# A change to a kernel

A Trainium2 kernel in Tile for eight cores. Each change is traced through the code before it is run; then its result is given, and at the end why.

## The inputs

From the reference program:

~~~python
kernel_name = 'mk_rec_standalone_d1_rec_r8_47feda'
_drawn_inputs = setup_float32
def setup_float32(seed: int=0):
    np.random.seed(seed)
    _w = jnp.asarray
    def _rec_inputs():
        import jax
        import jax.numpy as jnp
        _rk = jax.random.key(0)
        r_x = jax.random.bernoulli(jax.random.fold_in(_rk, 1), 0.0003262, (512, 12288)).astype(jnp.float32)
        return r_x
    r_x = _rec_inputs()
    def _L0_rec_setup():
        import jax, jax.numpy as jnp
        import numpy as np
        B = 256
        IN_DIM = 12288
        H1 = 256
        H2 = 32
        key = jax.random.key(0)
        ks = jax.random.split(key, 7)
        x = (jax.random.uniform(ks[0], (B, IN_DIM), dtype=jnp.float32) < 32.0 / IN_DIM).astype(jnp.float32)
        s1 = 1.0 / np.sqrt(IN_DIM)
        s2 = 1.0 / np.sqrt(H1)
        s3 = 1.0 / np.sqrt(H2)
        return {'x': x, 'W1': jax.random.normal(ks[1], (H1, IN_DIM), dtype=jnp.float32) * s1, 'b1': jax.random.normal(ks[2], (H1,), dtype=jnp.float32) * s1, 'W2': jax.random.normal(ks[3], (H2, H1), dtype=jnp.float32) * s2, 'b2': jax.random.normal(ks[4], (H2,), dtype=jnp.float32) * s2, 'Wout': jax.random.normal(ks[5], (1, H2), dtype=jnp.float32) * s3, 'bout': jax.random.normal(ks[6], (1,), dtype=jnp.float32) * s3}
    _L0_rec_all = _L0_rec_setup()
    _L0_rec_in = {k: v for k, v in _L0_rec_all.items() if k in ('W1', 'b1', 'W2', 'b2', 'Wout', 'bout')}
    del _L0_rec_all
    return {'r_x': r_x, 'L0_rec_W1': _L0_rec_in['W1'], 'L0_rec_b1': _L0_rec_in['b1'], 'L0_rec_W2': _L0_rec_in['W2'], 'L0_rec_b2': _L0_rec_in['b2'], 'L0_rec_Wout': _L0_rec_in['Wout'], 'L0_rec_bout': _L0_rec_in['bout']}
def setup_float32(seed=0):
    import zlib
    import numpy as np
    out = dict(_drawn_inputs(seed))
    spreads = {}
    factors = {'L0_rec_b1': 4.287}
    for name, (base, spread) in spreads.items():
        noise = np.random.default_rng([zlib.crc32(name.encode()), seed]).standard_normal(out[name].shape)
        drawn = base * np.exp(spread * noise) if base else spread * noise
        out[name] = jnp.asarray(drawn.astype(out[name].dtype))
    for name, factor in factors.items():
        out[name] = (out[name] * factor).astype(out[name].dtype)
    return out
def setup_inputs():
    return {k: jnp.asarray(v).astype(jnp.bfloat16) for k, v in setup_float32(0).items()}
~~~

## The kernel

This version passes the check below.

~~~python
from concourse import mybir
import concourse.bass as bass
BF = mybir.dt.bfloat16
F32 = mybir.dt.float32
ACT = mybir.ActivationFunctionType
ALU = mybir.AluOpType
AXL = ("core_a", "core_b", "hbm")
G = [list(range(8))]
def input_shard_spec():
    return {"r_x": (None, AXL), "L0_rec_W1": (None, AXL)}
def kernel(tc, ins, outs):
    nc = tc.nc
    x, w1 = ins["r_x"], ins["L0_rec_W1"]
    b1, w2, b2 = ins["L0_rec_b1"], ins["L0_rec_W2"], ins["L0_rec_b2"]
    wo, bo = ins["L0_rec_Wout"], ins["L0_rec_bout"]
    out = outs[0]
    KS = x.shape[1]
    KG = KS // 4
    NC = KG // 64
    with tc.sbuf_pool(name="sb", bufs=1) as sb, tc.psum_pool(name="mp", bufs=1) as mp, tc.psum_pool(name="ap", bufs=2) as ap:
        ident = sb.tile([128, 128], BF, name="ident")
        nc.gpsimd.memset(ident[:], 1.0)
        nc.gpsimd.affine_select(out=ident[:], in_=ident[:], compare_op=ALU.is_equal,
                                fill=0.0, base=0, pattern=[[-1, 128]], channel_multiplier=1)
        wn = [sb.tile([128, 4, KG], BF, name=f"wn{i}") for i in range(2)]
        xn = [sb.tile([128, 4, KG], BF, name=f"xn{i}") for i in range(4)]
        eng = [nc.sync, nc.scalar, nc.gpsimd]
        cnt = [0]
        def load(dst, src):
            for g in range(4):
                e = eng[cnt[0] % 3]
                cnt[0] += 1
                e.dma_start(out=dst[32 * g:32 * (g + 1), :, :],
                            in_=src[:, KG * g:KG * (g + 1)].rearrange("(q j) k -> j q k", j=32))
        load(wn[0], w1[0:128, :])
        load(xn[0], x[0:128, :])
        load(wn[1], w1[128:256, :])
        for i in range(1, 4):
            load(xn[i], x[128 * i:128 * (i + 1), :])
        w2s = sb.tile([32, 256], BF, name="w2s")
        nc.scalar.dma_start(out=w2s[:], in_=w2[:, :])
        b1b = sb.tile([128, 2], BF, name="b1b")
        nc.sync.dma_start(out=b1b[:], in_=b1[:].rearrange("(h p) -> p h", p=128))
        b2b = sb.tile([32, 1], BF, name="b2b")
        nc.scalar.dma_start(out=b2b[:], in_=b2[:].unsqueeze(1))
        wob = sb.tile([32, 1], BF, name="wob")
        nc.sync.dma_start(out=wob[:], in_=wo[:, :].rearrange("a p -> p a"))
        bob = sb.tile([1, 1], BF, name="bob")
        nc.scalar.dma_start(out=bob[:], in_=bo[:].unsqueeze(1))
        b1f = sb.tile([128, 2], F32, name="b1f")
        b2f = sb.tile([32, 1], F32, name="b2f")
        bof = sb.tile([1, 1], F32, name="bof")
        nc.gpsimd.tensor_copy(b1f[:], b1b[:])
        nc.gpsimd.tensor_copy(b2f[:], b2b[:])
        nc.gpsimd.tensor_copy(bof[:], bob[:])
        wt = [sb.tile([128, NC, 4, 32], F32, name=f"wt{i}") for i in range(2)]
        xt = [sb.tile([128, NC, 4, 32], F32, name=f"xt{i}") for i in range(4)]
        def transp(dst, src, parts=2):
            s = src[:].bitcast(F32).rearrange("p q (c i) -> p q c i", i=32)
            d = dst[:].rearrange("p c q j -> p q c j")
            st = NC // parts
            for c in range(0, NC, st):
                nc.vector.transpose(d[:, :, c:c + st, :], s[:, :, c:c + st, :])
        def view(t):
            return t[:].rearrange("p c q j -> p c (q j)").bitcast(BF).rearrange("p c (r e) -> p c r e", e=2)
        send = sb.tile([128, 8, 2, 64], BF, name="send")
        accs = {}
        def mm(b, h):
            if b not in accs:
                accs[b] = ap.tile([128, 2, 128], F32, name="acc")
            a, wv, xv = accs[b][:, h, :], view(wt[h]), view(xt[b])
            n = 0
            for c in range(NC):
                for e in range(2):
                    nc.tensor.matmul(a, wv[:, c, :, e], xv[:, c, :, e], start=(n == 0), stop=(n == 2 * NC - 1))
                    n += 1
            nc.scalar.copy(send[:, 2 * b:2 * b + 2, h, :], a.rearrange("p (s c) -> p s c", s=2))
        transp(wt[0], wn[0])
        transp(xt[0], xn[0])
        mm(0, 0)
        transp(wt[1], wn[1])
        mm(0, 1)
        for b in range(1, 4):
            transp(xt[b], xn[b])
            mm(b, 0)
            mm(b, 1)
        recv = sb.tile([128, 8, 128], BF, name="recv")
        with tc.collective(replica_groups=G, shared_outs=[recv[:]], sems=1) as cc:
            (s0,) = cc.sems
            inc = cc.remote_dma_broadcast_einops(recv[:], send[:].rearrange("p r h c -> p r (h c)"), remote_sem=s0,
                                                 rearrange="R p S c -> S p R c")
            cc.wait_inc(s0, inc, acquire=[recv[:]])
        w2t = sb.tile([128, 2, 32], BF, name="w2t")
        p2 = mp.tile([128, 2, 32], BF, name="p2")
        for h in range(2):
            nc.tensor.transpose(p2[:, h, :], w2s[:, 128 * h:128 * (h + 1)], ident[0:32, 0:32])
        nc.scalar.copy(w2t[:], p2[:])
        hs = mp.tile([128, 128], F32, name="hs")
        for r in range(8):
            nc.tensor.matmul(hs[:], ident[:], recv[:, r, :], start=(r == 0), stop=(r == 7))
        h1a = sb.tile([128, 64], BF, name="h1a")
        h1b = sb.tile([128, 64], BF, name="h1b")
        nc.vector.tensor_scalar(h1a[:], hs[:, 0:64], b1f[:, 0:1], 0.0, op0=ALU.add, op1=ALU.max)
        nc.scalar.activation(h1b[:], hs[:, 64:128], ACT.Relu, bias=b1f[:, 1:2])
        p3 = mp.tile([32, 64], F32, name="p3")
        nc.tensor.matmul(p3[:], w2t[:, 0, :], h1a[:], start=True, stop=False)
        nc.tensor.matmul(p3[:], w2t[:, 1, :], h1b[:], start=False, stop=True)
        h2 = sb.tile([32, 64], BF, name="h2")
        nc.vector.tensor_scalar(h2[:], p3[:], b2f[:], 0.0, op0=ALU.add, op1=ALU.max)
        p4 = mp.tile([1, 64], F32, name="p4")
        nc.tensor.matmul(p4[:], wob[:], h2[:], start=True, stop=True)
        y = sb.tile([1, 64], BF, name="y")
        nc.vector.tensor_scalar(y[:], p4[:], bof[:], None, op0=ALU.add)
        yall = sb.tile([1, 8, 64], BF, name="yall")
        with tc.collective(replica_groups=G, shared_outs=[yall[:]], sems=1) as cc:
            (s0,) = cc.sems
            inc = cc.remote_dma_broadcast_einops(yall[:], y[:], remote_sem=s0, repeat="R p f -> S p R f")
            cc.wait_inc(s0, inc, acquire=[yall[:]])
        nc.sync.dma_start(out=out[:, :].rearrange("(o n) c -> o (n c)", o=1), in_=yall[:].rearrange("p r f -> p (r f)"))
~~~

## The check

Each version is built for the chip and then run in the instruction-level simulator with its race detector on. The run must end, and the outputs must be finite and agree with the reference within bounds. A version can fail by a data race, a semaphore race, a deadlock, NaN or inf, wrong values, a read of memory that it has not written, or a refusal by the build. The simulator fills memory that was never written with NaN and refuses most reads of bytes that still belong to an earlier tile. Tile gives a tile its slot at its first write; tiles of one tag take their slots in the order in which the code first writes them, while other ready work may be reordered; a deadlock over slots is found when the kernel is built.

## Change 1, to the kernel above

~~~diff
--- before.py
+++ after.py
@@ -6,6 +6,8 @@
 ALU = mybir.AluOpType
 AXL = ("core_a", "core_b", "hbm")
 G = [list(range(8))]
+CH = [64, 128, 128, 128, 64]
+N_WARM = 10
 def input_shard_spec():
     return {"r_x": (None, AXL), "L0_rec_W1": (None, AXL)}
 def kernel(tc, ins, outs):
@@ -17,45 +19,52 @@
     KS = x.shape[1]
     KG = KS // 4
     NC = KG // 64
-    with tc.sbuf_pool(name="sb", bufs=1) as sb, tc.psum_pool(name="mp", bufs=1) as mp, tc.psum_pool(name="ap", bufs=2) as ap:
+    with tc.sbuf_pool(name="sb", bufs=1) as sb, tc.psum_pool(name="tp", bufs=2) as tp, \
+            tc.psum_pool(name="mp", bufs=1) as mp, tc.psum_pool(name="ap", bufs=3) as ap, tc.manual_schedule():
+        wn = sb.tile([128, 4, KG], BF, name="wn")
+        wb = sb.tile([128, KS], BF, name="wb")
+        xn = [sb.tile([128, n // 32, KG], BF, name=f"xn{i}") for i, n in enumerate(CH)]
+        def ld(e, dst, src, g):
+            e.dma_start(out=dst[32 * g:32 * (g + 1), :, :],
+                        in_=src[:, KG * g:KG * (g + 1)].rearrange("(q j) k -> j q k", j=32))
+        offs = [sum(CH[:i]) for i in range(len(CH))]
+        xsrc = [x[o:o + n, :] for o, n in zip(offs, CH)]
+        S, A, P = nc.sync, nc.scalar, nc.gpsimd
+        wa_src = w1[0:128, :]
+        ld(S, wn, wa_src, 0)
+        ld(A, wn, wa_src, 1)
+        ld(P, wn, wa_src, 2)
+        ld(S, wn, wa_src, 3)
+        A.dma_start(out=wb[:], in_=w1[128:256, :])
+        for i in range(len(CH)):
+            ld(P, xn[i], xsrc[i], 0)
+            ld(S, xn[i], xsrc[i], 1)
+            ld(A, xn[i], xsrc[i], 2)
+            ld((S, P)[i % 2], xn[i], xsrc[i], 3)
+        w2s = sb.tile([32, 256], BF, name="w2s")
+        S.dma_start(out=w2s[:], in_=w2[:, :])
+        b1b = sb.tile([128, 2], BF, name="b1b")
+        S.dma_start(out=b1b[:], in_=b1[:].rearrange("(h p) -> p h", p=128))
+        b2b = sb.tile([32, 1], BF, name="b2b")
+        S.dma_start(out=b2b[:], in_=b2[:].unsqueeze(1))
+        wob = sb.tile([32, 1], BF, name="wob")
+        S.dma_start(out=wob[:], in_=wo[:, :].rearrange("a p -> p a"))
+        bob = sb.tile([1, 1], BF, name="bob")
+        S.dma_start(out=bob[:], in_=bo[:].unsqueeze(1))
+        zer = sb.tile([128, 512], BF, name="zer")
+        nc.vector.memset(zer[:], 0.0)
+        warm = sb.tile([1, 1], F32, name="warm")
+        nc.scalar.copy(warm[:], zer[0:1, 0:1])
         ident = sb.tile([128, 128], BF, name="ident")
         nc.gpsimd.memset(ident[:], 1.0)
         nc.gpsimd.affine_select(out=ident[:], in_=ident[:], compare_op=ALU.is_equal,
                                 fill=0.0, base=0, pattern=[[-1, 128]], channel_multiplier=1)
-        wn = [sb.tile([128, 4, KG], BF, name=f"wn{i}") for i in range(2)]
-        xn = [sb.tile([128, 4, KG], BF, name=f"xn{i}") for i in range(4)]
-        eng = [nc.sync, nc.scalar, nc.gpsimd]
-        cnt = [0]
-        def load(dst, src):
-            for g in range(4):
-                e = eng[cnt[0] % 3]
-                cnt[0] += 1
-                e.dma_start(out=dst[32 * g:32 * (g + 1), :, :],
-                            in_=src[:, KG * g:KG * (g + 1)].rearrange("(q j) k -> j q k", j=32))
-        load(wn[0], w1[0:128, :])
-        load(xn[0], x[0:128, :])
-        load(wn[1], w1[128:256, :])
-        for i in range(1, 4):
-            load(xn[i], x[128 * i:128 * (i + 1), :])
-        w2s = sb.tile([32, 256], BF, name="w2s")
-        nc.scalar.dma_start(out=w2s[:], in_=w2[:, :])
-        b1b = sb.tile([128, 2], BF, name="b1b")
-        nc.sync.dma_start(out=b1b[:], in_=b1[:].rearrange("(h p) -> p h", p=128))
-        b2b = sb.tile([32, 1], BF, name="b2b")
-        nc.scalar.dma_start(out=b2b[:], in_=b2[:].unsqueeze(1))
-        wob = sb.tile([32, 1], BF, name="wob")
-        nc.sync.dma_start(out=wob[:], in_=wo[:, :].rearrange("a p -> p a"))
-        bob = sb.tile([1, 1], BF, name="bob")
-        nc.scalar.dma_start(out=bob[:], in_=bo[:].unsqueeze(1))
-        b1f = sb.tile([128, 2], F32, name="b1f")
-        b2f = sb.tile([32, 1], F32, name="b2f")
-        bof = sb.tile([1, 1], F32, name="bof")
-        nc.gpsimd.tensor_copy(b1f[:], b1b[:])
-        nc.gpsimd.tensor_copy(b2f[:], b2b[:])
-        nc.gpsimd.tensor_copy(bof[:], bob[:])
-        wt = [sb.tile([128, NC, 4, 32], F32, name=f"wt{i}") for i in range(2)]
-        xt = [sb.tile([128, NC, 4, 32], F32, name=f"xt{i}") for i in range(4)]
-        def transp(dst, src, parts=2):
+        hs = mp.tile([128, 512], F32, name="hs")
+        for i in range(N_WARM):
+            nc.tensor.matmul(hs[:], zer[:, 0:128], zer[:], start=True, stop=True)
+        wt = [sb.tile([128, NC, 4, 32], F32, name="wt0"), sb.tile([128, NC, 4, 32], F32, name="wt1")]
+        xt = [sb.tile([128, NC, n // 32, 32], F32, name=f"xt{i}") for i, n in enumerate(CH)]
+        def transp(dst, src, parts):
             s = src[:].bitcast(F32).rearrange("p q (c i) -> p q c i", i=32)
             d = dst[:].rearrange("p c q j -> p q c j")
             st = NC // parts
@@ -64,56 +73,61 @@
         def view(t):
             return t[:].rearrange("p c q j -> p c (q j)").bitcast(BF).rearrange("p c (r e) -> p c r e", e=2)
         send = sb.tile([128, 8, 2, 64], BF, name="send")
-        accs = {}
-        def mm(b, h):
-            if b not in accs:
-                accs[b] = ap.tile([128, 2, 128], F32, name="acc")
-            a, wv, xv = accs[b][:, h, :], view(wt[h]), view(xt[b])
-            n = 0
-            for c in range(NC):
+        transp(wt[0], wn, 2)
+        wbv = wb[:].rearrange("p (g c i e) -> p g c i e", g=4, i=32, e=2)
+        w1v = view(wt[1])
+        for c in range(0, NC, 3):
+            p = tp.tile([128, 3, 2, 128], BF, name="tps")
+            for j in range(3):
                 for e in range(2):
-                    nc.tensor.matmul(a, wv[:, c, :, e], xv[:, c, :, e], start=(n == 0), stop=(n == 2 * NC - 1))
-                    n += 1
-            nc.scalar.copy(send[:, 2 * b:2 * b + 2, h, :], a.rearrange("p (s c) -> p s c", s=2))
-        transp(wt[0], wn[0])
-        transp(xt[0], xn[0])
-        mm(0, 0)
-        transp(wt[1], wn[1])
-        mm(0, 1)
-        for b in range(1, 4):
-            transp(xt[b], xn[b])
-            mm(b, 0)
-            mm(b, 1)
+                    nc.tensor.transpose(p[:, j, e, :], wbv[:, :, c + j, :, e], ident[:])
+            nc.scalar.copy(w1v[:, c:c + 3, :, :].rearrange("p c r e -> p c e r"), p[:])
+        for i, n in enumerate(CH):
+            transp(xt[i], xn[i], 2)
+            a = ap.tile([128, 2, 128], F32, name="acc")
+            xv = view(xt[i])
+            o = offs[i]
+            for h in range(2):
+                wv = view(wt[h])
+                m = 0
+                for c in range(NC):
+                    for e in range(2):
+                        nc.tensor.matmul(a[:, h, 0:n], wv[:, c, :, e], xv[:, c, :, e], start=(m == 0), stop=(m == 2 * NC - 1))
+                        m += 1
+                nc.scalar.copy(send[:, o // 64:(o + n) // 64, h, :], a[:, h, 0:n].rearrange("p (s c) -> p s c", c=64))
         recv = sb.tile([128, 8, 128], BF, name="recv")
-        with tc.collective(replica_groups=G, shared_outs=[recv[:]], sems=1) as cc:
-            (s0,) = cc.sems
+        yall = sb.tile([1, 8, 64], BF, name="yall")
+        b1f = sb.tile([128, 2], F32, name="b1f")
+        b2f = sb.tile([32, 1], F32, name="b2f")
+        bof = sb.tile([1, 1], F32, name="bof")
+        nc.gpsimd.tensor_copy(b1f[:], b1b[:])
+        nc.gpsimd.tensor_copy(b2f[:], b2b[:])
+        nc.gpsimd.tensor_copy(bof[:], bob[:])
+        with tc.collective(replica_groups=G, shared_outs=[recv[:], yall[:]], sems=2) as cc:
+            s0, s1 = cc.sems
             inc = cc.remote_dma_broadcast_einops(recv[:], send[:].rearrange("p r h c -> p r (h c)"), remote_sem=s0,
                                                  rearrange="R p S c -> S p R c")
             cc.wait_inc(s0, inc, acquire=[recv[:]])
-        w2t = sb.tile([128, 2, 32], BF, name="w2t")
-        p2 = mp.tile([128, 2, 32], BF, name="p2")
-        for h in range(2):
-            nc.tensor.transpose(p2[:, h, :], w2s[:, 128 * h:128 * (h + 1)], ident[0:32, 0:32])
-        nc.scalar.copy(w2t[:], p2[:])
-        hs = mp.tile([128, 128], F32, name="hs")
-        for r in range(8):
-            nc.tensor.matmul(hs[:], ident[:], recv[:, r, :], start=(r == 0), stop=(r == 7))
-        h1a = sb.tile([128, 64], BF, name="h1a")
-        h1b = sb.tile([128, 64], BF, name="h1b")
-        nc.vector.tensor_scalar(h1a[:], hs[:, 0:64], b1f[:, 0:1], 0.0, op0=ALU.add, op1=ALU.max)
-        nc.scalar.activation(h1b[:], hs[:, 64:128], ACT.Relu, bias=b1f[:, 1:2])
-        p3 = mp.tile([32, 64], F32, name="p3")
-        nc.tensor.matmul(p3[:], w2t[:, 0, :], h1a[:], start=True, stop=False)
-        nc.tensor.matmul(p3[:], w2t[:, 1, :], h1b[:], start=False, stop=True)
-        h2 = sb.tile([32, 64], BF, name="h2")
-        nc.vector.tensor_scalar(h2[:], p3[:], b2f[:], 0.0, op0=ALU.add, op1=ALU.max)
-        p4 = mp.tile([1, 64], F32, name="p4")
-        nc.tensor.matmul(p4[:], wob[:], h2[:], start=True, stop=True)
-        y = sb.tile([1, 64], BF, name="y")
-        nc.vector.tensor_scalar(y[:], p4[:], bof[:], None, op0=ALU.add)
-        yall = sb.tile([1, 8, 64], BF, name="yall")
-        with tc.collective(replica_groups=G, shared_outs=[yall[:]], sems=1) as cc:
-            (s0,) = cc.sems
-            inc = cc.remote_dma_broadcast_einops(yall[:], y[:], remote_sem=s0, repeat="R p f -> S p R f")
-            cc.wait_inc(s0, inc, acquire=[yall[:]])
+            w2t = sb.tile([128, 2, 32], BF, name="w2t")
+            p2 = tp.tile([128, 2, 32], BF, name="tps")
+            for h in range(2):
+                nc.tensor.transpose(p2[:, h, :], w2s[:, 128 * h:128 * (h + 1)], ident[0:32, 0:32])
+            nc.scalar.copy(w2t[:], p2[:])
+            for r in range(8):
+                nc.tensor.matmul(hs[:, 0:128], ident[:], recv[:, r, :], start=(r == 0), stop=(r == 7))
+            h1a = sb.tile([128, 64], BF, name="h1a")
+            h1b = sb.tile([128, 64], BF, name="h1b")
+            nc.vector.tensor_scalar(h1a[:], hs[:, 0:64], b1f[:, 0:1], 0.0, op0=ALU.add, op1=ALU.max)
+            nc.scalar.activation(h1b[:], hs[:, 64:128], ACT.Relu, bias=b1f[:, 1:2])
+            p3 = mp.tile([32, 64], F32, name="p3")
+            nc.tensor.matmul(p3[:], w2t[:, 0, :], h1a[:], start=True, stop=False)
+            nc.tensor.matmul(p3[:], w2t[:, 1, :], h1b[:], start=False, stop=True)
+            h2 = sb.tile([32, 64], BF, name="h2")
+            nc.vector.tensor_scalar(h2[:], p3[:], b2f[:], 0.0, op0=ALU.add, op1=ALU.max)
+            p4 = mp.tile([1, 64], F32, name="p4")
+            nc.tensor.matmul(p4[:], wob[:], h2[:], start=True, stop=True)
+            y = sb.tile([1, 64], BF, name="y")
+            nc.vector.tensor_scalar(y[:], p4[:], bof[:], None, op0=ALU.add)
+            inc = cc.remote_dma_broadcast_einops(yall[:], y[:], remote_sem=s1, repeat="R p f -> S p R f")
+            cc.wait_inc(s1, inc, acquire=[yall[:]])
         nc.sync.dma_start(out=out[:, :].rearrange("(o n) c -> o (n c)", o=1), in_=yall[:].rearrange("p r f -> p (r f)"))
~~~

### Trace

1. Diff, hunk by hunk.
- Constants `CH = [64,128,128,128,64]` and `N_WARM = 10`.
- Pools: new PSUM pool `tp` (bufs=2), `ap` goes 2 to 3, `tc.manual_schedule()` is entered.
- Loads: `wn` is one tile, `wb` [128, KS] takes W1 rows 128:256 in natural layout, `xn` is five tiles cut by `CH`; the queues change.
- New `zer`, `warm`; ten matmuls write `hs`, now [128, 512].
- `xt` is five tiles; `wt[1]` is filled by TensorE transposes through tag `tps` and a ScalarE copy.
- Main loop: one `acc` per chunk, columns 0:n, copy into `send`.
- The two collectives become one, `shared_outs=[recv[:], yall[:]]`, `sems=2`, with the tail compute inside; `p2` takes tag `tps`; the bias casts move above it.

2. Sizes. Eight shards of 12288 give KS = 1536, KG = 384, NC = 6. PSUM by tag: `tps` is 3*2*128*2 = 1536 B, one bank, two slots; `hs` is 512*4 = 2048 B, exactly one bank; `p3` and `p4` take one each; `acc` is 1024 B, padded to a bank, three slots. The sum is 2 + 3 + 3 = 8 banks, and the Trainium skill's PSUM page gives 8 per partition. It fits with none spare. SBUF holds a few tens of KiB at most, so no sum is needed.

3. Chunk offsets: 0, 64, 192, 320, 448, ending at 512. First trip: `send[:, 0:1, h, :]`, source [128, 64] seen as [128, 1, 64]. Second: `send[:, 1:3]`, source [128, 2, 64]. Fourth: 5:7. Last: `send[:, 7:8]`. All eight row blocks and both h are written once before the broadcast reads `send`.

4. Do the narrow chunks load and transpose correctly? For n = 64, `xn` is [128, 2, 384]; `ld` writes 32 partitions per g, and its source `"(q j) k -> j q k"` gives [32, 2, 384]. Four calls g = 0..3 fill all partitions. `transp` sees 192 fp32 as 6*32, with st = 3, so c = 0 and c = 3 cover all six. The destination is [128, 6, 2, 32], rearranged to p q c j, matching [128, 2, 3, 32] pieces. `view` gives r = 64, so the moving operand has 64 columns against `a[:, h, 0:64]`. The shapes agree.

5. Does the new path for the second half of W1 produce the same layout as the first? In the block path, partition 32g+i of chunk c holds, for row r, the pair k = 384g + 64c + 2i + e. In the new path `"p (g c i e)"` with 4*6*32*2 = 1536 gives the same k. `wbv[:, :, c + j, :, e]` is [128, 4, 32]: flattened column 32g+i becomes output partition 32g+i, and source row p becomes output column. The ScalarE copy writes `w1v[:, c:c+3]` rearranged to p c e r from `p[:]` as p, j, e, r. Trip c = 0 fills chunks 0..2, trip c = 3 fills 3..5. Element order matches `xv`, so the contraction pairs equal k.

6. Are those transposes legal? Data in SBUF is bf16, the identity is bf16, the output is bf16 PSUM, and the Trainium skill states that transposes write the input dtype. Each output run is 128 unit-step elements beginning at a multiple of 256 B, which satisfies the two-slots-per-word warning. The input has two free dims, steps 384 and 2, totalling 128 columns. The Trainium skill does not say that a stationary operand must have one free dim; an operand is described as start address plus step/count pairs. A builder shape check on this is not visible and remains a small risk. The ScalarE read has partition plus three free dims, and so does its SBUF write.

7. Who fills `ident` before PE uses it? `nc.gpsimd.memset` and `affine_select` are written above the transposes, and Tile's tracking makes PE wait. `zer` is memset on VectorE before the matmuls and the `warm` copy. `wb` is written whole by one ScalarE-queue DMA.

8. Can the warm matmuls contaminate the result? Each has start=True on the `hs` bank and writes zeros to 512 columns. Later r = 0 on `hs[:, 0:128]` has start=True, which clears the bank's bits and overwrites; r = 1..7 add. Reads touch only columns 0:128. Same-engine PE writes land in issue order. Clean.

9. Two groups in one `acc` bank: h = 0 runs its 12 matmuls to stop before h = 1 starts. The second start clears bits, not data, and h = 0 never adds again. The ScalarE copy of h = 0 against PE writing h = 1 in the same bank is a collision candidate; both go through one tile, and same-bank accesses of two engines within a tensor are serialised by Tile. Likewise VectorE and ScalarE reading `hs` halves. Does `manual_schedule` drop that? Its name concerns order, and no explicit semaphore is written in its place; its inside is not printed.

10. Slots under code order. `tps`: trips c = 0 and c = 3 take the two slots, `p2` waits for the ScalarE copy of the first, which precedes it in ScalarE order. `acc`: chunk 3 waits for chunk 0's two copies, which need only PE work already issued. PE waits on VectorE for `xt[i]`, and for its transposes VectorE waits only on DMAs. ScalarE's first copy follows its DMA issues. No cycle is found.

11. The merged collective. s0 counts arrivals in `recv`, s1 arrivals in `yall`; each has its own returned `inc` and own `wait_inc`. A fast peer may send `yall` while this core is still busy: it raises s1 only, so it cannot satisfy the s0 wait. `yall` is in `shared_outs` at entry, has its own tag, and no other instruction writes it, so an early write hits nothing. A peer can send y only after its own s0 wait, within the same collective.

12. Order inside the block. `recv` is read by matmuls after `acquire=[recv[:]]`. `y` is written by VectorE in code before the second broadcast reads it. The output DMA reads `yall` after its acquire. `b1f`, `b2f`, `bof` are cast on GpSimd from SBUF tiles before the block, with loads `b1b`, `b2b`, `bob` above; `w2s` and `wob` are loaded as well. The open point is whether compute inside the block is still tracked; nothing printed says it is exempt.

13. Weighing: no certain fault was found. The riskiest new access is peers writing `yall` from the merged collective; it is closed by `shared_outs=[recv[:], yall[:]], sems=2` with separate waits. The remaining doubt is a builder refusal of the two-dim transpose input or of compute inside the collective. The forecast is a pass.

Verdict before the run: it passes the check (chance of passing: 83 in 100).

### Result

The version was refused by the build.

~~~text
AssertionError: matmul: the stationary operand (lhsT) lowers to [[1536, 128], [384, 4], [2, 32]], which must be a [K, M] pattern with exactly one free dimension (got 3 dims including the partition dim); slice or rearrange lhsT so its free dims merge (the compiler back end: "RHS AP can only have one free dimension")
~~~

## Trying a fix

Step 6 saw steps 384 and 2 in the transpose input and took them for a small risk; the build refuses them. The lhsT [[1536, 128], [384, 4], [2, 32]] is `wbv[:, :, c + j, :, e]`: 1536 is the row of `wb`, g steps 384, i steps 2. To merge, g would have to step 32*2 = 64. The change's natural load, `A.dma_start(out=wb[:], in_=w1[128:256, :])`, left each chunk's four g pieces 384 apart. This repair puts them side by side and keeps column 32g+i for k = 384g + 64c + 2i + e. The DMA can do this while loading, with TensorE's transposes and the ScalarE copy kept. The other stationary operands, from `zer`, `view`, `w2s`, `ident`, `w2t` and `wob`, have one free dimension already.

~~~diff
--- before.py
+++ after.py
@@ -23,5 +23,5 @@
             tc.psum_pool(name="mp", bufs=1) as mp, tc.psum_pool(name="ap", bufs=3) as ap, tc.manual_schedule():
         wn = sb.tile([128, 4, KG], BF, name="wn")
-        wb = sb.tile([128, KS], BF, name="wb")
+        wb = sb.tile([128, NC, 4, 64], BF, name="wb")
         xn = [sb.tile([128, n // 32, KG], BF, name=f"xn{i}") for i, n in enumerate(CH)]
         def ld(e, dst, src, g):
@@ -36,5 +36,7 @@
         ld(P, wn, wa_src, 2)
         ld(S, wn, wa_src, 3)
-        A.dma_start(out=wb[:], in_=w1[128:256, :])
+        for g in range(4):
+            A.dma_start(out=wb[:, :, g, :],
+                        in_=w1[128:256, KG * g:KG * (g + 1)].rearrange("p (c k) -> p c k", k=64))
         for i in range(len(CH)):
             ld(P, xn[i], xsrc[i], 0)
@@ -75,5 +77,5 @@
         send = sb.tile([128, 8, 2, 64], BF, name="send")
         transp(wt[0], wn, 2)
-        wbv = wb[:].rearrange("p (g c i e) -> p g c i e", g=4, i=32, e=2)
+        wbv = wb[:].rearrange("p c g k -> p c (g k)").rearrange("p c (r e) -> p c r e", e=2)
         w1v = view(wt[1])
         for c in range(0, NC, 3):
@@ -81,5 +83,5 @@
             for j in range(3):
                 for e in range(2):
-                    nc.tensor.transpose(p[:, j, e, :], wbv[:, :, c + j, :, e], ident[:])
+                    nc.tensor.transpose(p[:, j, e, :], wbv[:, c + j, :, e], ident[:])
             nc.scalar.copy(w1v[:, c:c + 3, :, :].rearrange("p c r e -> p c e r"), p[:])
         for i, n in enumerate(CH):
~~~

Each transpose now reads one free dimension, step 2 and count 128. Four DMAs of [128, 6, 64] fill all 1536 elements per partition of `wb`, so its space is unchanged and no element stays unwritten. Column 32g+i still carries k = 384g + 64c + 2i + e, so both operands pair. The added DMAs bring three-dimensional patterns of the rank already used by `ld`. A second refusal or race in the merged collective, hidden until now, is the larger risk; a pass is likely. Chance of passing: 79 in 100.

The patched version passed the check.

The run confirms that the regrouped `wb` is accepted and gives right values in the simulator, where alone the patched version ran. It cures the fault: four DMAs still feed the TensorE transposes and the ScalarE copy. It gives up the single natural-layout load, whose rows were 3072 B, for runs of 128 B. An on-chip copy of `wb` into a grouped tile would be another place to mend.

## Why change 1 failed

The rule that decides the case comes from the message: a stationary operand has exactly one free dimension. The Trainium skill gives a transpose as `out = in.T @ identity` and a matmul as `lhsT.T @ rhs`, which makes the slice of `wb` that operand. Before the change both halves of W1 went through `nc.vector.transpose`, and TensorE read them only as `wv[:, c, :, e]`, whose free dims merge.

On a chip. The build refuses this version, so no program exists and nothing reaches a chip.

The trace in hindsight. Step 6 reached the place and let it go. It wrote "The input has two free dims, steps 384 and 2, totalling 128 columns", and step 13 left it as a "remaining doubt".

The general start-address-plus-pairs layout was taken as enough for the stationary side. The printed code offered a comparison: `wv[:, c, :, e]`, `w2s[:, 128 * h:128 * (h + 1)]`, `w2t[:, 0, :]`, `wob[:]` and `ident[:]` all have one free dim. The slice of `wbv` was the only stationary operand whose dims could not merge.

The conclusion of step 11 stands. `cc.wait_inc` only declares the count; the matmuls reading `recv` wait for it, and `y` depends on them. Step 13's other doubt, compute inside the collective, is unchanged in the patched version, which passed.

To carry over. When a change feeds a strided slice to a TensorE matmul or transpose as the stationary operand, write out its step/count pairs and check that the free dims merge into one: each outer step must equal the inner step times the inner count.
